# A change to a kernel

A Trainium2 kernel in raw Bass. Each change is traced through the code before it is run; then its result is given, and at the end why.

## The inputs

From the reference program:

~~~python
kernel_name = 'mk_perceiver_d1_seqx_r4_c85bb1'
~~~

The reference program's inputs, by name, type and shape:

~~~text
x: float32 [32, 64, 512]
ctx_2048: float32 [32, 256, 512]
mask_BxSx4224_bf0: bool [32, 64, 1056]
L0_xattn_wq: float32 [512, 512]
L0_xattn_wk: float32 [512, 512]
L0_xattn_wv: float32 [512, 512]
L0_xattn_wo: float32 [512, 512]
L0_attn_W_Q: float32 [16, 512, 128]
L0_attn_b_Q: float32 [16, 128]
L0_attn_W_K: float32 [16, 512, 128]
L0_attn_b_K: float32 [16, 128]
L0_attn_W_V: float32 [16, 512, 128]
L0_attn_b_V: float32 [16, 128]
L0_attn_W_O: float32 [16, 128, 512]
L0_attn_b_O: float32 [512]
L0_ffn_gate_up_packed: int32 [2816, 64]
L0_ffn_gate_up_scales: float16 [4, 2816]
L0_ffn_down_packed: int32 [512, 176]
L0_ffn_down_scales: float16 [11, 512]
~~~

## The kernel

This version passes the check below. Parts that the changes do not touch are left out, as marked.

~~~python
from contextlib import ExitStack
import concourse.bass as bass
from concourse import mybir
F32 = mybir.dt.float32
F16 = mybir.dt.float16
I32 = mybir.dt.int32
ALU = mybir.AluOpType
ACT = mybir.ActivationFunctionType
P = 128
B, S, D = 32, 64, 512
KV = 256
TOK = B * S
TILE = 512
NT = TOK // TILE
TT = TILE // P
KD = D // P
HEADS, DH = 16, 128
HALF = DH // 2
PAIRS = HEADS // 2
FF = 1408
FB = FF // P
LN_EPS = 1e-5
RMS_EPS = 1e-6
LOWEST = -3.0e38
XS = 2.0 ** 8
WS = 2.0 ** 11
AS = 2.0 ** 6
XATTN_SCALE = float(D) ** -0.5
HEAD_SCALE = float(DH) ** -0.5
RSQRT_MAGIC = 0x5F3759DF
class Banks:
    def __init__(self, nc, ctx, name, before, body):
        self.filled = [ctx.enter_context(nc.semaphore(f"{name}_bank{b}_filled")) for b in range(8)]
        self.moved = [ctx.enter_context(nc.semaphore(f"{name}_bank{b}_moved")) for b in range(8)]
        self.ahead, self.uses, self.at = [0] * 8, [0] * 8, {}
        for unit, bank in before:
            self.at["before", unit] = (bank, self.ahead[bank])
            self.ahead[bank] += 1
        for unit, bank in body:
            self.at["body", unit] = (bank, self.uses[bank])
            self.uses[bank] += 1
    def place(self, t, unit):
        if t is None:
            return self.at["before", unit]
        bank, k = self.at["body", unit]
        return bank, t * self.uses[bank] + (self.ahead[bank] + k)
    def bank(self, t, unit):
        return self.place(t, unit)[0]
    def wait_room(self, pe, t, unit):
        bank, earlier = self.place(t, unit)
        if not (isinstance(earlier, int) and earlier == 0):
            pe.wait_ge(self.moved[bank], earlier)
    def wait_filled(self, eng, t, unit):
        bank, earlier = self.place(t, unit)
        eng.wait_ge(self.filled[bank], earlier + 1)
    def wait_moved(self, eng, t, unit):
        bank, earlier = self.place(t, unit)
        eng.wait_ge(self.moved[bank], earlier + 1)
    def before(self, t, unit):
        bank, k = self.at["body", unit]
        behind = self.ahead[bank] + k + 1 - self.uses[bank]
        assert behind >= 0
        return bank, t * self.uses[bank] + behind
    def wait_filled_before(self, eng, t, unit):
        bank, count = self.before(t, unit)
        eng.wait_ge(self.filled[bank], count)
    def wait_moved_before(self, eng, t, unit):
        bank, count = self.before(t, unit)
        eng.wait_ge(self.moved[bank], count)
    def fills(self, ins, t, unit):
        ins.then_inc(self.filled[self.bank(t, unit)], 1)
    def moves(self, ins, t, unit):
        ins.then_inc(self.moved[self.bank(t, unit)], 1)
ROOT_STEPS = 2 + 9
RMS_STEPS = 1 + ROOT_STEPS
def inverse_root(dve, stat, done):
    var, half, y, y2 = stat["var"], stat["half"], stat["y"], stat["y2"]
    done(dve.tensor_scalar(half[:, :], var[:, :].bitcast(I32), 1, None, ALU.logical_shift_right))
    done(dve.tensor_scalar(y[:, :].bitcast(I32), half[:, :], -1, RSQRT_MAGIC, ALU.mult, ALU.add))
    for _ in range(3):
# ... lines 81 to 87 stand in the diff
        dve.wait_ge(step, t * steps + n[0])
        if not isinstance(t, int):
            dve.nop(nofuse=True)
    def done(ins, wait=True):
        ins.then_inc(step, 1)
        n[0] += 1
        if wait:
            all_done()
    if 1 in parts:
        for i in range(blocks):
# ... lines 98 to 118 stand in the diff
        (lh, ll), (rh, rl) = left[i], right[i]
        pe.matmul(out, lh, rh, start=(first and i == 0), stop=False)
        pe.matmul(out, lh, rl, start=False, stop=False)
        last = pe.matmul(out, ll, rh, start=False, stop=(final and i == k - 1))
    return last
def stat_buffers(sb):
    return {"six": sb("ln_six", [P, TT, 6], F32), "meanvar": sb("ln_meanvar", [P, TT, 2], F32),
            "var": sb("ln_var", [P, TT], F32), "half": sb("ln_half", [P, TT], I32),
            "y": sb("ln_y", [P, TT], F32), "y2": sb("ln_y2", [P, TT], F32)}
HALF_TILE = 2 * P
NH = TOK // HALF_TILE
def xattn_phase(nc, psum, ident, x_rows, ctx_kv, ctx_t, wq, wk, wv, wo, own_new, identity, x1_rows, w_hi, w_lo, w_rows, xn, stat,
                head_weights, hqk_hi, hqk_lo, mask_loaded_x1_stored):
    with ExitStack() as ctx:
        def sb(name, shape, dt):
            return ctx.enter_context(nc.sbuf_tensor("xa_" + name, shape, dt))
        def sem(name):
            return ctx.enter_context(nc.semaphore("xa_" + name))
        xt_hi, xt_lo = sb("xt_hi", [P, 2, KD, HALF_TILE], F16), sb("xt_lo", [P, 2, KD, HALF_TILE], F16)
        q_t, k_t = sb("q_t", [P, 2, KD, HALF_TILE], F32), sb("k_t", [P, 2, KD, HALF_TILE], F32)
        v_new = sb("v_new", [P, 2, D], F32)
        kv = sb("kv", [P, 2, 4, D], F32)
# ... lines 141 to 149 left out
        rows_loaded = [sem("rows0_loaded"), sem("rows1_loaded")]
        x_loaded, res_loaded = [sem("x0_loaded"), sem("x1_loaded")], [sem("res0_loaded"), sem("res1_loaded")]
        first_x1_loaded = sem("first_x1_loaded")
        kv_loaded, kv_t_loaded = [sem(f"kv{p}_loaded") for p in range(2)], [sem(f"kv_t{p}_loaded") for p in range(2)]
        w_hi_done, w_lo_done = sem("w_hi_done"), sem("w_lo_done")
        head_hi_done, head_lo_done = sem("head_hi_done"), sem("head_lo_done")
        ln_step, xn_ready, xt_hi_done = sem("ln_step"), sem("xn_ready"), sem("xt_hi_done")
        x1_ln_step, x1_ready = sem("x1_ln_step"), sem("x1_ready")
        low_top_ready, exp_done = sem("low_top_ready"), sem("exp_done")
        inv_ready, att_hi_done = sem("inv_ready"), sem("att_hi_done")
        identity_loaded = sem("identity_loaded")
        x1_stored = [sem("even_x1_stored"), sem("odd_x1_stored")]
        turn_x = [(("x", i), 6 + i) for i in range(2)]
        before = turn_x + [(("q", i), 2 + i) for i in range(2)] + [(("k", i), 6 + i) for i in range(2)] + \
# ... lines 164 to 169 left out
        banks = Banks(nc, ctx, "xa", before, body)
# ... lines 171 to 176 left out
        def psum_of(t, unit, n=512):
            return psum[:, banks.bank(t, unit), 0:n]
        def rows_of(tensor, first, n):
            return tensor[first:first + n, :].rearrange("(b p) d -> p b d", p=P)
        def block_of(i):
            return slice(i * P, (i + 1) * P)
        block = ctx.enter_context(nc.Block())
        @block.sync
        def _(sp):
            def load_x(j):
                sp.dma_start(xn[:, 2 * (j % 2):2 * (j % 2) + 2, :], rows_of(x_rows, j * HALF_TILE, HALF_TILE)).then_inc(x_loaded[j % 2], 16)
            def load_weight(i, w):
                sp.dma_start(w_rows[:, i % 2, :].rearrange("p (b d) -> p b d", d=D), rows_of(w, 0, D)).then_inc(rows_loaded[i % 2], 16)
# ... lines 190 to 216 left out
            for j in range(NH):
                last_tile = j == NH - 1
# ... lines 219 to 256 left out
        def _(pe):
            def turn_xn(j):
                pe.wait_ge(xn_ready, 2 * j + 2)
                for i in range(2):
                    t, unit = turned(j, i)
                    banks.wait_room(pe, t, unit)
                    for k in range(2):
                        for b in range(2):
                            last = pe.transpose(psum[:, banks.bank(t, unit), (2 * k + b) * P:(2 * k + b + 1) * P],
                                                xn[:, 2 * (j % 2) + b, block_of(2 * i + k)], ident[:, :])
                    banks.fills(last, t, unit)
# ... lines 268 to 347 left out
            for j in range(NH):
                last_tile = j == NH - 1
# ... lines 350 to 379 left out
        def _(act):
# ... lines 381 to 391 left out
            def move_qk(j, w, i):
                t, unit = made(j, "qk"[w], i)
                to = (q_t, k_t)[w]
# ... lines 395 to 412 left out
            for j in range(NH):
                last_tile = j == NH - 1
# ... lines 415 to 443 left out
            def normalize(j):
                dve.wait_ge(x_loaded[j % 2], 16 * (j // 2 + 1))
                at = slice(2 * (j % 2), 2 * (j % 2) + 2)
                layernorm(dve, j, xn[:, at, :], xn[:, at, :], stat, ln_step, xn_ready, blocks=2)
# ... lines 448 to 509 left out
                    banks.moves(dve.scalar_tensor_tensor(att_lo[:, p, :, :].rearrange("p a b -> p (a b)"), psum_of(j, ("turn", p)), AS,
                                                         att_hi[:, p, :, :].rearrange("p a b -> p (a b)"), ALU.mult, ALU.subtract),
                                j, ("turn", p))
# ... lines 513 to 533 left out
    def bank(self, unit):
        return self.where[unit][0]
    def earlier(self, runs, unit):
        bank, count = self.where[unit]
# ... lines 538 to 541 left out
    def wait_room(self, pe, runs, unit):
        n = self.earlier(runs, unit)
        if not (isinstance(n, int) and n == 0):
            pe.wait_ge(self.moved[self.bank(unit)], n)
    def wait_filled(self, eng, runs, unit):
        eng.wait_ge(self.filled[self.bank(unit)], self.earlier(runs, unit) + 1)
    def wait_moved(self, eng, runs, unit):
        eng.wait_ge(self.moved[self.bank(unit)], self.earlier(runs, unit) + 1)
    def fills(self, ins, unit):
        ins.then_inc(self.filled[self.bank(unit)], 1)
    def moves(self, ins, unit):
        ins.then_inc(self.moved[self.bank(unit)], 1)
# ... lines 554 to 557 left out
        flat = hqk_lo[:, :, :].rearrange("p a n -> p (a n)")
        at = [0]
# ... lines 560 to 563 left out
        self.x2 = hqk_hi[:, :, :].rearrange("p a n -> p (a n)").bitcast(F32).rearrange("p (b d) -> p b d", d=D)
# ... lines 565 to 586 left out
        last = pe.matmul(out, z_lo[:, i, at], wo_hi[:, head, :], start=False, stop=(head == HEADS - 1))
# ... lines 588 to 591 left out
def heads_phase(nc, psum, ident, x1_rows, xn, stat, head_weights, hqk_hi, hqk_lo, w_rows, b_q, b_k, b_v,
                rope_cos, rope_sin, causal, w_o, wo_hi, wo_lo, z_scratch, first_z, x1_stored, small_loaded_z_stored,
                early, early_sems, b_o, shifts, gu_scales, gu_codes):
    with ExitStack() as ctx:
        def sb(name, shape, dt):
            return ctx.enter_context(nc.sbuf_tensor("hd_" + name, shape, dt))
        def sem(name):
            return ctx.enter_context(nc.semaphore("hd_" + name))
# ... lines 600 to 602 left out
        xt_hi, xt_lo = sb("xt_hi", [P, KD, TILE], F16), sb("xt_lo", [P, KD, TILE], F16)
# ... lines 604 to 619 left out
        ln_step, xn_ready, xt_hi_done = sem("ln_step"), sem("xn_ready"), sem("xt_hi_done")
# ... lines 621 to 624 left out
        banks = Sections(nc, ctx, "hd", {
            "turn": [(("x", k), k) for k in range(KD)],
            "proj": [(("q", 0), 0), (("q", 1), 1), (("k", 0), 2), (("k", 1), 3), (("v", 0), 6), (("v", 1), 7)],
            "att": [("scores", 4), ("probs", 5), (("z", 0), 0), (("z", 1), 1)],
            "last": [("last_scores", 2), ("last_probs", 3), (("last_z", 0), 0), (("last_z", 1), 1)] +
                    [(("merge", i), MERGE_BANKS[0] + i) for i in range(TT)],
        })
        def psum_of(unit):
            return psum[:, banks.bank(unit), :]
# ... lines 634 to 654 left out
            def tile(t, last_tile):
                step(Step(t * PAIRS, t + 1, 0, 1, first_of=None if last_tile else t))
                on_the_side(t, last_tile)
                with eng.Fori(1, PAIRS - 1) as n:
                    step(Step(t * PAIRS + n, t + 1, n, n + 1))
                if not last_tile:
                    step(Step(t * PAIRS + (PAIRS - 1), t + 1, PAIRS - 1, 0, turn_next=True))
# ... lines 662 to 667 left out
        def _(sp):
# ... lines 669 to 699 left out
            def step(s):
# ... lines 701 to 718 left out
        def _(pool):
            def step(s):
# ... lines 721 to 737 left out
        def _(pe):
            def turn_xn(runs, nth):
                if nth is not None:
                    pe.wait_ge(xn_ready, nth * TT)
                for k in range(KD):
                    banks.wait_room(pe, runs, ("x", k))
                    for i in range(TT):
                        last = pe.transpose(psum_of(("x", k))[:, i * P:(i + 1) * P], xn[:, i, k * P:(k + 1) * P], ident[:, :])
                    banks.fills(last, ("x", k))
# ... lines 747 to 750 left out
            def project(s, w, half):
                unit = ("qk"[w], half)
                banks.wait_room(pe, s.runs_proj, unit)
                pair = s.next_pair
# ... lines 755 to 760 left out
            def step(s):
# ... lines 762 to 825 left out
        def _(act):
            def first_halves(runs):
                for k in range(KD):
                    banks.wait_filled(act, runs, ("x", k))
                    act.activation(xt_hi[:, k, :], psum_of(("x", k)), ACT.Copy).then_inc(xt_hi_done, 1)
            first_halves({})
            for k in range(KD):
                if k >= 2:
                    act.wait_ge(loaded[k % 2], 16)
                act.activation(wv_hi[:, k, :], w_rows[:, k % 2, :], ACT.Copy, scale=WS).then_inc(w_hi_done, 1)
            def step(s):
                if s.turn_next:
                    first_halves(s.runs_turn)
                if s.att:
                    act.wait_ge(low_top_ready, s.a + 1)
                    for n in range(SEQS):
                        last = act.activation(probs[:, n, :], probs[:, n, :], ACT.Exp, bias=low_top[:, n:n + 1],
                                              scale=HEAD_SCALE, accum_out=total[:, n:n + 1])
# ... lines 844 to 850 left out
                    for h in range(2):
# ... lines 852 to 855 left out
                        act.activation(z_hi[:, h, :], psum_of((s.z, h)), ACT.Identity,
                                       bias=bias_v[:, bass.ds(s.pair * 2 + h, 1)]).then_inc(z_hi_done, 1)
                if s.proj:
                    for half in range(2):
                        unit = ("v", half)
                        banks.wait_filled(act, s.runs_proj, unit)
                        banks.moves(act.activation(v[:, 2 * half:2 * half + 2, :].rearrange("p i d -> p (i d)"), psum_of(unit), ACT.Copy,
                                                   scale=AS / (XS * WS)), unit)
            act.wait_ge(bias_scaled, 2)
            act.wait_ge(zeros_set, 1)
            def on_the_side(t, last_tile):
                act.wait_ge(loaded[0], t * 16 + 32)
                act.activation(w_rows[:, 0, :], w_rows[:, 0, :], ACT.Copy, scale=WS).then_inc(wo_scaled, 1)
                act.wait_ge(wo_scaled, t + 1)
                act.activation(wo_hi[:, bass.ds(t * 4, 4), :].rearrange("p n m -> p (n m)"), w_rows[:, 0, :],
                               ACT.Copy).then_inc(wo_hi_done, 1)
            for_each_step(nc.scalar, on_the_side, step)
        @block.vector
        def _(dve):
            def second_halves(runs, nth):
                for k in range(KD):
                    dve.wait_ge(xt_hi_done, nth * KD + (k + 1))
                    banks.moves(dve.tensor_tensor(xt_lo[:, k, :], psum_of(("x", k)), xt_hi[:, k, :], ALU.subtract), ("x", k))
            second_halves({}, 0)
            for k in range(KD):
                dve.wait_ge(w_hi_done, k + 1)
                dve.scalar_tensor_tensor(wv_lo[:, k, :], w_rows[:, k % 2, :], WS, wv_hi[:, k, :],
                                         ALU.mult, ALU.subtract).then_inc(w_lo_done, 1)
            dve.wait_ge(small_loaded_z_stored, 16 * HEADS_SMALL)
            dve.tensor_scalar(bias[:, :, :, :].rearrange("p a b q -> p (a b q)"), bias[:, :, :, :].rearrange("p a b q -> p (a b q)"),
                              XS * WS, None, ALU.mult).then_inc(bias_scaled, 1)
            dve.tensor_scalar(bias_v[:, :], bias_v[:, :], AS, None, ALU.mult).then_inc(bias_scaled, 1)
            dve.wait_ge(bias_scaled, 2)
            dve.memset(probs_t[:, :, :, :], 0.0).then_inc(zeros_set, 1)
            def by_sequence(ap):
                return ap.rearrange("p (s n) -> p s n", n=S)
            def table(t):
# ... lines 893 to 899 stand in the diff
                    banks.wait_filled(dve, s.runs_proj, unit)
                    for tab, slot in (first, second):
                        last = dve.scalar_tensor_tensor(by_sequence(products[:, w, slot, :]), by_sequence(psum_of(unit)),
                                                        bias[:, w, half, bass.ds(s.next_pair, 1)], table(tab), ALU.add, ALU.mult)
                    banks.moves(last, unit)
                banks.wait_moved(dve, s.runs_proj, ("qk"[w], 1))
                dve.tensor_tensor(rotated[HALF:P, w, 0, :], products[0:HALF, w, 1, :], products[0:HALF, w, 3, :], ALU.add)
                dve.tensor_tensor(rotated[0:HALF, w, 1, :], products[HALF:P, w, 0, :], products[HALF:P, w, 2, :],
                                  ALU.subtract).then_inc(added_dve, 1)
            def step(s):
                if s.turn_next:
                    second_halves(s.runs_turn, s.turns)
                if s.att:
                    banks.wait_filled(dve, s.runs_scores, s.scores)
                    dve.nop(nofuse=True)
                    for n in range(SEQS):
                        last = dve.tensor_tensor_reduce(probs[:, n, :], psum_of(s.scores)[:, n * S:(n + 1) * S], mask[:, :], 1.0, LOWEST,
                                                        ALU.add, ALU.max, top[:, n:n + 1])
                    banks.moves(last, s.scores)
                    banks.wait_moved(dve, s.runs_scores, s.scores)
                    dve.tensor_scalar(low_top[:, :], top[:, :], -HEAD_SCALE, None, ALU.mult).then_inc(low_top_ready, 1)
# ... lines 921 to 923 left out
                    dve.tensor_tensor(probs[:, :, :], probs[:, :, :], inv_total[:, :].unsqueeze(2).broadcast_to([P, SEQS, S]),
                                      ALU.mult).then_inc(probs_ready, 1)
# ... lines 926 to 939 left out
FS = 2.0 ** 6
HS = 1.0 / FS
FP4_AS_F16 = 2.0 ** 14
GU = 2 * FF
# ... lines 944 to 954 left out
def merge_phase(nc, psum, z_scratch, x1_rows, wo_hi, wo_lo, gu_codes, down_codes, down_scales,
                first_z, z_stored, early, early_sems, xn, stat, gu, gu_scale, down_hi, down_lo):
    with ExitStack() as ctx:
        def sb(name, shape, dt):
            return ctx.enter_context(nc.sbuf_tensor("mg_" + name, shape, dt))
        def sem(name):
            return ctx.enter_context(nc.semaphore("mg_" + name))
        z_pairs, x2 = (first_z, early.second_z), early.x2
# ... lines 963 to 969 left out
        gu_loaded = [sem("gu0_loaded"), sem("gu1_loaded")]
        down_loaded, step, gu_decoded = sem("down_loaded"), sem("step"), sem("gu_decoded")
        hi_done, lo_done, value_ready = sem("hi_done"), sem("lo_done"), sem("value_ready")
        x1_loaded, x1_ready = sem("x1_loaded"), sem("x1_ready")
        z_loaded = [sem("z0_loaded"), sem("z1_loaded")]
        z_used = [sem("z0_used"), sem("z1_used")]
        merged, added, ln_step, xn_ready = sem("merged"), sem("added"), sem("ln_step"), sem("xn_ready")
# ... lines 977 to 980 left out
        jobs = []
# ... lines 982 to 988 left out
        def _(sp):
# ... lines 990 to 1020 left out
        def _(pool):
# ... lines 1022 to 1031 left out
        def _(pe):
# ... lines 1033 to 1048 left out
        def _(act):
            for n, (_, _, _, hi, _) in enumerate(jobs):
                act.wait_ge(value_ready, n + 1)
                act.activation(hi, value[:, n % 2, 0:hi.shape[-1]], ACT.Copy).then_inc(hi_done, 1)
        @block.vector
        def _(dve):
            steps = [0]
            def last(ins):
                steps[0] += 1
                ins.then_inc(step, 1)
                dve.wait_ge(step, steps[0])
# ... lines 1060 to 1078 left out
            def decode(job):
# ... lines 1080 to 1083 left out
                c, bit, scale, hi, lo = jobs[job]
# ... lines 1085 to 1094 left out
                dve.scalar_tensor_tensor(value[:, job % 2, 0:w], as_f16, FP4_AS_F16 * FS, scale, ALU.mult, ALU.mult).then_inc(value_ready, 1)
            def add(t, i):
# ... lines 1097 to 1101 left out
                dve.wait_ge(x1_ready, b + 1)
                dve.scalar_tensor_tensor(x2[:, b, :], psum[:, bank_of(t, i), :], ZW_UNSCALE, x2[:, b, :], ALU.mult, ALU.add).then_inc(added, 1)
            pieces = len(gu_jobs) + len(jobs)
            share = -(-pieces // (NT * TT))
            for b in range(NT * TT):
                for n in range(b * share, min((b + 1) * share, pieces)):
                    if n < len(gu_jobs):
                        decode_gu(n)
                    else:
                        decode(n - len(gu_jobs))
                add(b // TT, b % TT)
# ... lines 1113 to 1119 stand in the diff
        def sem(name):
            return ctx.enter_context(nc.semaphore("ff_" + name))
        UNITS, SLOTS = 2 * FB, 5
        xt_hi, xt_lo = sb("xt_hi", [P, KD, TILE], F16), sb("xt_lo", [P, KD, TILE], F16)
        part = sb("part", [P, SLOTS, 2, TILE], F32)
        gate = sb("gate", [P, 2, TILE], F32)
# ... lines 1126 to 1317 stand in the diff
    z = nc.dram_tensor("z_scratch", (2, HEADS, DH, TOK), F16).ap()
    with ExitStack() as ctx:
        psum = ctx.enter_context(nc.psum_tensor("psum", [P, 8, 512], F32))
        ident = ctx.enter_context(nc.sbuf_tensor("ident", [P, P], F32))
        x1_stored, z_stored = ctx.enter_context(nc.semaphore("x1_stored")), ctx.enter_context(nc.semaphore("z_stored"))
        def sb(name, shape, dt):
            return ctx.enter_context(nc.sbuf_tensor(name, shape, dt))
        wo_hi, wo_lo = sb("wo_hi", [P, HEADS, D], F16), sb("wo_lo", [P, HEADS, D], F16)
        xn, stat = sb("xn", [P, TT, D], F32), stat_buffers(sb)
        w_rows = sb("w_rows", [P, 2, HEADS * DH], F32)
        first_z = tuple(w_rows[:, i, :].bitcast(F16).rearrange("p (h t) -> p h t", t=TILE) for i in range(2))
        hqk_hi, hqk_lo = sb("hqk_hi", [P, 2 * KD, HEADS * DH], F16), sb("hqk_lo", [P, 2 * KD, HEADS * DH], F16)
        early, early_sems = Early(hqk_hi, hqk_lo), EarlySems(nc, ctx)
        xattn_phase(nc, psum, ident, x.rearrange("b s d -> (b s) d"), ctx_2048, ctx_t, wq, wk, wv, wo,
                    own_new, identity, x1, wo_hi, wo_lo, w_rows, xn, stat, head_weights, hqk_hi, hqk_lo, x1_stored)
        heads_phase(nc, psum, ident, x1, xn, stat, head_weights, hqk_hi, hqk_lo, w_rows, b_q, b_k, b_v,
                    rope_cos, rope_sin, causal, w_o, wo_hi, wo_lo, z, first_z, x1_stored, z_stored,
                    early, early_sems, b_o, shifts, gu_scales, gu_codes)
        gu, gu_scale = sb("gu", [P, KD, GU], F16), sb("gu_scale", [P, 2 * FB * KD], F32)
# ... lines 1337 to 1346 stand in the diff
def _constants():
    import numpy as np
    own_new = np.zeros((P, KV + P), np.float32)
    at = np.arange(P)
    own = at[:, None] // S == at[None, :] // S
    own_new[:, KV:] = np.where(own, 0.0, -1.0e30)
    causal = np.where(at[None, :S] <= at[:, None] % S, 0.0, -1.0e30).astype(np.float32)
    inv_freq = (1.0 / np.float32(10000.0) ** (np.arange(0, DH, 2, dtype=np.float32) / np.float32(DH))).astype(np.float32)
    freqs = np.outer(inv_freq, np.arange(S, dtype=np.float32)).astype(np.float32)
    unscale = np.float32(1.0 / (XS * WS))
    rope = {f"rope_{f.__name__}": np.tile(f(freqs).astype(np.float32) * unscale, (2, 1)) for f in (np.cos, np.sin)}
# ... lines 1358 to 1361 left out
    at = np.arange(P)
# ... lines 1363 to 1396 left out
def kernel(**inputs):
# ... lines 1398 to 1403 left out
    for name, a in [(n, _laid_out(n, inputs)) for n in _INS] + list(_constants().items()):
        a = _np.ascontiguousarray(a)
        arrays[f"in_{name}_dram"] = a
        args.append(nc.dram_tensor(f"in_{name}_dram", a.shape, _mybir.dt.from_np(a.dtype), kind="ExternalInput").ap())
# ... lines 1408 to 1411 left out
~~~

## The check

Each version is built for the chip and then run in the instruction-level simulator with its race detector on. The run must end, and the outputs must be finite and agree with the reference within bounds. A version can fail by a data race, a semaphore race, a deadlock, NaN or inf, wrong values, a read of memory that it has not written, or a refusal by the build. The simulator fills memory that was never written with NaN and refuses most reads of bytes that still belong to an earlier tile. The race detector takes semaphore waits and drains, with what follows from them, as order. Queue order serves between TensorE's matmuls and transposes, except in the row-tile case below; on another engine it does not order a compute instruction's write after an earlier compute instruction's read, whatever the distance. It also counts as data races, when nothing orders them, two engines on one PSUM bank and 32-partition quadrant, reads included; two matmuls from different row tiles of one tiling mode into one bank and quadrant; and two Pool instructions in which different Q7 cores both read or both write the same 16 partitions, the cores being counted from each operand's start partition. A wait on an engine's compute instruction covers its earlier compute instructions. Most reads of SBUF or PSUM bytes last written under another tensor's name are refused, padding included.

## Change 1, to the kernel above

~~~diff
--- before.py
+++ after.py
@@ -81,7 +81,7 @@
         done(dve.tensor_tensor(y2[:, :], y[:, :], y[:, :], ALU.mult))
         done(dve.scalar_tensor_tensor(y2[:, :], y2[:, :], -0.5, var[:, :], ALU.mult, ALU.mult))
         done(dve.scalar_tensor_tensor(y[:, :], y2[:, :], 1.5, y[:, :], ALU.add, ALU.mult))
-def layernorm(dve, t, src, dst, stat, step, ready, by_code=False, parts=(1, 2), blocks=TT):
+def layernorm(dve, t, src, dst, stat, step, ready, by_code=False, parts=(1, 2, 3), blocks=TT):
     n = [0]
     steps = 2 * blocks + 1 + ROOT_STEPS + 1
     def all_done():
@@ -98,21 +98,22 @@
             done(dve.bn_stats(stat["six"][:, i, :], src[:, i, :]), wait=(i == blocks - 1))
         for i in range(blocks):
             done(dve.bn_aggr(stat["meanvar"][:, i, :], stat["six"][:, i, :]), wait=(i == blocks - 1))
-    if 2 not in parts:
+    now = {k: v[:, 0:blocks] for k, v in stat.items() if k not in ("six", "meanvar")}
+    y = now["y"]
+    if 2 in parts:
+        n[0] = 2 * blocks
+        done(dve.tensor_scalar(now["var"], stat["meanvar"][:, 0:blocks, 1], LN_EPS, None, ALU.add))
+        inverse_root(dve, now, done)
+        done(dve.tensor_scalar(y, y, XS, None, ALU.mult))
+        assert n[0] == steps
+    if 3 not in parts:
         return
-    n[0] = 2 * blocks
-    now = {k: v[:, 0:blocks] for k, v in stat.items() if k not in ("six", "meanvar")}
-    done(dve.tensor_scalar(now["var"], stat["meanvar"][:, 0:blocks, 1], LN_EPS, None, ALU.add))
-    inverse_root(dve, now, done)
-    y = now["y"]
-    done(dve.tensor_scalar(y, y, XS, None, ALU.mult))
     for i in range(blocks):
         to, from_ = dst[:, i, :], src[:, i, :]
         if by_code:
             to = to.rearrange("p (g j w) -> p g j w", g=KD, j=8)
             from_ = from_.rearrange("p (g w j) -> p g j w", g=KD, j=8)
         dve.tensor_scalar(to, from_, stat["meanvar"][:, i, 0:1], y[:, i:i + 1], ALU.subtract, ALU.mult).then_inc(ready, 1)
-    assert n[0] == steps
 def three_passes(pe, out, left, right, first=True, final=True):
     k = len(left)
     for i in range(k):
@@ -893,7 +894,7 @@
                 return t[:, :].unsqueeze(1).broadcast_to([P, TILE // S, S])
             def on_the_side(t, last_tile):
                 if not last_tile:
-                    layernorm(dve, t, xn, xn, stat, ln_step, xn_ready, parts=(2,))
+                    layernorm(dve, t, xn, xn, stat, ln_step, xn_ready, parts=(2, 3))
             def rotate(s, w):
                 for half, (first, second) in enumerate((((cos, 0), (sin, 1)), ((sin, 2), (cos, 3)))):
                     unit = ("qk"[w], half)
@@ -1113,7 +1114,7 @@
                 if b == TT - 1:
                     dve.wait_ge(added, TT)
                     layernorm(dve, 0, x2[:, 0:TT, :], xn, stat, ln_step, xn_ready, by_code=True)
-def ffn_phase(nc, psum, ident, x2, xn, stat, gu, gu_scale, down_hi, down_lo, h_hi, h_lo, result, out_rows):
+def ffn_phase(nc, psum, ident, x2, xn, stat, gu, gu_scale, down_hi, down_lo, h_pairs, result, junk, out_rows):
     with ExitStack() as ctx:
         def sb(name, shape, dt):
             return ctx.enter_context(nc.sbuf_tensor("ff_" + name, shape, dt))
@@ -1126,192 +1127,242 @@
         hidden = sb("hidden", [P, 2, TILE], F32)
         squares = sb("squares", [P, TT], F32)
         rms = {k: sb("rms_" + k, [P, TT], I32 if k == "half" else F32) for k in ("var", "half", "y", "y2")}
-        ln_step, xn_ready, xt_hi_done, out_stored = sem("ln_step"), sem("xn_ready"), sem("xt_hi_done"), sem("out_stored")
+        ln_step, xn_ready, xt_hi_done = sem("ln_step"), sem("xn_ready"), sem("xt_hi_done")
+        out_stored = [sem("out0_stored"), sem("out1_stored")]
         h_hi_done, h_lo_done = sem("h_hi_done"), sem("h_lo_done")
         squares_done, rms_step = sem("squares_done"), sem("rms_step")
         summed, silu_done, hidden_done = sem("summed"), sem("silu_done"), sem("hidden_done")
-        warm = [(("warm", i), i) for i in range(4)]
-        turn = [(("x", k), 4 + k) for k in range(KD)]
-        hid = [((u, g), (4 + 4 * u + g) % 8) for u in range(UNITS) for g in range(KD)]
-        banks = Banks(nc, ctx, "ff", warm + turn, hid + [(("y", i), i) for i in range(TT - 1)] + turn + [(("y", TT - 1), TT - 1)])
-        def psum_of(t, unit):
-            return psum[:, banks.bank(t, unit), :]
+        early, late = range(FB - 2), range(FB - 2, FB)
+        jobs = [(i, b) for i in (0, 1) for b in early] + [(i, b) for i in (0, 1) for b in late] + [(i, b) for i in (2, 3) for b in range(FB)]
+        pair = len(jobs) // 2
+        def jobs_at(t):
+            if t == NT - 1:
+                return [jobs], None
+            first = pair if t == 0 else len(early)
+            per_unit = [0] * UNITS
+            if first < pair:
+                for n in range(pair - first):
+                    per_unit[n // 2] += 1
+                start = -(-(pair - first) // 2) + 3
+                spaces = [start + n // 2 for n in range(pair)]
+            else:
+                spaces = [3 + n * (UNITS - 4) // pair for n in range(pair)]
+            for u in spaces:
+                per_unit[u] += 1
+            at, split = first, []
+            for n in per_unit:
+                split.append(jobs[at:at + n])
+                at += n
+            assert at == len(jobs)
+            return [jobs[0:first]], split
+        def block_done_before(t, i):
+            _, split = jobs_at(t)
+            if split is None:
+                return None
+            for u in range(UNITS):
+                if (i, FB - 1) in split[u]:
+                    return u
+            return -1
+        ROTATE = 6
+        in_order = [("x", 0, k) for k in range(KD)]
+        for t in range(NT):
+            in_order += [("p", t, u, g) for u in range(UNITS) for g in range(KD)]
+            if t < NT - 1:
+                in_order += [("x", t + 1, k) for k in range(KD)]
+        placed = [(unit, n % ROTATE) for n, unit in enumerate(in_order)]
+        placed += [(("y", t, i), i - 2 if t == NT - 1 and i >= 2 else ROTATE + i % 2) for t in range(NT) for i in range(TT)]
+        banks = Banks(nc, ctx, "ff", placed, [])
+        def psum_of(unit):
+            return psum[:, banks.bank(None, unit), :]
         def block_of(i):
             return slice(i * P, (i + 1) * P)
         def scale_of(u, g):
             at = (u % 2 * FB + u // 2) * KD + g
             return gu_scale[:, at:at + 1]
+        def slot_of(t, u):
+            return (t * UNITS + u) % SLOTS
         block = ctx.enter_context(nc.Block())
         @block.sync
         def _(sp):
-            with nc.sync.Fori(0, NT) as t:
-                for first, n in ((0, TT - 1), (TT - 1, 1)):
-                    banks.wait_moved(sp, t, ("y", first + n - 1))
-                    sp.nop(nofuse=True)
-                    sp.dma_start(out_rows[bass.ds(t * TILE + first * P, n * P), :].rearrange("(b p) d -> p b d", p=P),
-                                 result[:, first:first + n, :]).then_inc(out_stored, 16)
-            sp.wait_ge(out_stored, 32 * NT)
+            for t in range(NT):
+                for p in range(2):
+                    for i in (2 * p, 2 * p + 1):
+                        banks.wait_moved(sp, None, ("y", t, i))
+                    first = t * TILE + 2 * p * P
+                    sp.dma_start(out_rows[first:first + 2 * P, :].rearrange("(b p) d -> p b d", p=P),
+                                 result[:, 2 * p:2 * p + 2, :]).then_inc(out_stored[p], 16)
+            for p in range(2):
+                sp.wait_ge(out_stored[p], 16 * NT)
         @block.gpsimd
         def _(pool):
-            with nc.gpsimd.Fori(0, NT) as t:
+            for t in range(NT):
                 for b in range(FB + 2):
                     for u in (2 * b, 2 * b + 1) if b < FB else ():
                         for g in (2, 3):
-                            banks.wait_moved(pool, t, (u, g))
-                            pool.nop(nofuse=True)
-                        pool.tensor_tensor(part[:, u % SLOTS, 0, :], part[:, u % SLOTS, 0, :], part[:, u % SLOTS, 1, :],
-                                           ALU.add).then_inc(summed, 1)
+                            banks.wait_moved(pool, None, ("p", t, u, g))
+                        slot = slot_of(t, u)
+                        pool.tensor_tensor(part[:, slot, 0, :], part[:, slot, 0, :], part[:, slot, 1, :], ALU.add).then_inc(summed, 1)
                     if b >= 2:
-                        pool.wait_ge(h_hi_done, t * FB + (b - 1))
-                        pool.tensor_tensor(h_lo[:, b - 2, :], hidden[:, b % 2, :], h_hi[:, b - 2, :], ALU.subtract).then_inc(h_lo_done, 1)
+                        n = t * FB + b - 2
+                        pool.wait_ge(h_hi_done, n + 1)
+                        h_hi, h_lo = h_pairs[t % 2]
+                        pool.tensor_tensor(h_lo[:, b - 2, :], hidden[:, n % 2, :], h_hi[:, b - 2, :], ALU.subtract).then_inc(h_lo_done, 1)
         @block.tensor
         def _(pe):
-            def turn_xn(t, nth):
-                if t is not None:
-                    pe.wait_ge(xn_ready, nth * TT)
+            def turn_xn(t):
+                if t:
+                    pe.wait_ge(xn_ready, t * TT)
                 for k in range(KD):
-                    banks.wait_room(pe, t, ("x", k))
+                    unit = ("x", t, k)
+                    banks.wait_room(pe, None, unit)
                     for i in range(TT):
-                        last = pe.transpose(psum_of(t, ("x", k))[:, block_of(i)], xn[:, i, block_of(k)], ident[:, :])
-                    banks.fills(last, t, ("x", k))
-            turn_xn(None, 0)
-            for unit, _ in warm:
-                last = pe.transpose(psum_of(None, unit)[:, 0:P], ident[:, :], ident[:, :])
-                banks.fills(last, None, unit)
-            def tile(t, last_tile):
-                for k in range(KD):
-                    banks.wait_moved_before(pe, t, ("x", k))
-                for u in range(UNITS):
-                    first = u % 2 * FF + u // 2 * P
-                    for g in range(KD):
-                        banks.wait_room(pe, t, (u, g))
-                        pe.matmul(psum_of(t, (u, g)), gu[:, g, first:first + P], xt_hi[:, g, :], start=True, stop=False)
-                        last = pe.matmul(psum_of(t, (u, g)), gu[:, g, first:first + P], xt_lo[:, g, :], start=False, stop=True)
-                        banks.fills(last, t, (u, g))
-                def down(i, blocks):
-                    unit = ("y", i)
-                    if 0 in blocks:
-                        banks.wait_room(pe, t, unit)
-                    for b in blocks:
-                        if i == 0:
-                            pe.wait_ge(h_lo_done, t * FB + (b + 1))
-                        last = three_passes(pe, psum_of(t, unit), [(h_hi[:, b, block_of(i)], h_lo[:, b, block_of(i)])],
-                                            [(down_hi[:, b, :], down_lo[:, b, :])], first=(b == 0), final=(b == FB - 1))
-                    if FB - 1 in blocks:
-                        banks.fills(last, t, unit)
-                for blocks in (range(FB - 2), range(FB - 2, FB)):
-                    down(0, blocks)
-                    down(1, blocks)
-                for i in range(2, TT):
-                    if i == TT - 1 and not last_tile:
-                        turn_xn(t, t + 1)
-                    down(i, range(FB))
-            with nc.tensor.Fori(0, NT - 1) as t:
-                tile(t, False)
-            tile(NT - 1, True)
+                        last = pe.transpose(psum_of(unit)[:, block_of(i)], xn[:, i, block_of(k)], ident[:, :])
+                    banks.fills(last, None, unit)
+            def gate_up(t, u):
+                first = u % 2 * FF + u // 2 * P
+                for g in range(KD):
+                    unit = ("p", t, u, g)
+                    if u == 0:
+                        banks.wait_moved(pe, None, ("x", t, g))
+                    banks.wait_room(pe, None, unit)
+                    pe.matmul(psum_of(unit), gu[:, g, first:first + P], xt_hi[:, g, :], start=True, stop=False)
+                    banks.fills(pe.matmul(psum_of(unit), gu[:, g, first:first + P], xt_lo[:, g, :], start=False, stop=True), None, unit)
+            def down(t, i, b):
+                unit = ("y", t, i)
+                h_hi, h_lo = h_pairs[t % 2]
+                if b == 0:
+                    banks.wait_room(pe, None, unit)
+                if i == 0:
+                    pe.wait_ge(h_lo_done, t * FB + b + 1)
+                last = three_passes(pe, psum_of(unit), [(h_hi[:, b, block_of(i)], h_lo[:, b, block_of(i)])],
+                                    [(down_hi[:, b, :], down_lo[:, b, :])], first=(b == 0), final=(b == FB - 1))
+                if b == FB - 1:
+                    banks.fills(last, None, unit)
+            turn_xn(0)
+            for u in range(UNITS):
+                gate_up(0, u)
+            for t in range(NT):
+                (alone,), beside = jobs_at(t)
+                for i, b in alone:
+                    down(t, i, b)
+                if beside is not None:
+                    turn_xn(t + 1)
+                    for u in range(UNITS):
+                        gate_up(t + 1, u)
+                        for i, b in beside[u]:
+                            down(t, i, b)
         @block.scalar
         def _(act):
             def first_halves(t):
                 for k in range(KD):
-                    banks.wait_filled(act, t, ("x", k))
-                    act.activation(xt_hi[:, k, :], psum_of(t, ("x", k)), ACT.Copy).then_inc(xt_hi_done, 1)
-            first_halves(None)
-            for i, (unit, _) in enumerate(warm):
-                banks.wait_filled(act, None, unit)
-                banks.moves(act.activation(squares[:, i:i + 1], psum_of(None, unit)[:, 0:1], ACT.Copy), None, unit)
-            def tile(t, last_tile):
-                def scale_groups(u):
-                    if u >= SLOTS:
-                        b = (u - SLOTS) // 2
-                        act.wait_ge(hidden_done if u % 2 == 0 else silu_done, t * FB + (b + 1))
-                        act.nop(nofuse=True)
-                    for g in range(2):
-                        banks.wait_filled(act, t, (u, g))
-                        banks.moves(act.activation(part[:, u % SLOTS, g, :], psum_of(t, (u, g)), ACT.Copy, scale=scale_of(u, g)), t, (u, g))
-                def silu(b):
-                    if b >= 2:
-                        act.wait_ge(hidden_done, t * FB + (b - 1))
-                        act.nop(nofuse=True)
-                    act.wait_ge(summed, t * UNITS + (2 * b + 1))
-                    act.activation(gate[:, b % 2, :], part[:, 2 * b % SLOTS, 0, :], ACT.Silu, scale=1.0 / XS).then_inc(silu_done, 1)
+                    banks.wait_filled(act, None, ("x", t, k))
+                    act.activation(xt_hi[:, k, :], psum_of(("x", t, k)), ACT.Copy).then_inc(xt_hi_done, 1)
+            def scale_groups(t, u):
+                m = t * UNITS + u
+                if m >= SLOTS:
+                    act.wait_ge(hidden_done if u % 2 == 0 else silu_done, (m - SLOTS) // 2 + 1)
+                for g in range(2):
+                    unit = ("p", t, u, g)
+                    banks.wait_filled(act, None, unit)
+                    banks.moves(act.activation(part[:, slot_of(t, u), g, :], psum_of(unit), ACT.Copy, scale=scale_of(u, g)), None, unit)
+            def silu(t, b):
+                n = t * FB + b
+                if n >= 2:
+                    act.wait_ge(hidden_done, n - 1)
+                act.wait_ge(summed, t * UNITS + 2 * b + 1)
+                act.activation(gate[:, n % 2, :], part[:, slot_of(t, 2 * b), 0, :], ACT.Silu, scale=1.0 / XS).then_inc(silu_done, 1)
+            def hidden_hi(t, b):
+                n = t * FB + b
+                act.wait_ge(hidden_done, n + 1)
+                act.activation(h_pairs[t % 2][0][:, b, :], hidden[:, n % 2, :], ACT.Copy).then_inc(h_hi_done, 1)
+            def square(t, i):
+                if t:
+                    act.wait_ge(squares_done, (t - 1) * TT + i + 1)
+                banks.wait_filled(act, None, ("y", t, i))
+                act.activation(junk[:, i, :], psum_of(("y", t, i)), ACT.Square, accum_out=squares[:, i:i + 1]).then_inc(squares_done, 1)
+            for t in range(NT):
+                if t:
+                    for i in range(TT):
+                        if block_done_before(t - 1, i) == -1:
+                            square(t - 1, i)
+                first_halves(t)
                 for b in range(FB + 2):
                     if b < FB:
-                        scale_groups(2 * b)
+                        scale_groups(t, 2 * b)
                     if 1 <= b <= FB:
-                        silu(b - 1)
+                        silu(t, b - 1)
                     if b < FB:
-                        scale_groups(2 * b + 1)
+                        scale_groups(t, 2 * b + 1)
                     if b >= 2:
-                        act.wait_ge(hidden_done, t * FB + (b - 1))
-                        act.activation(h_hi[:, b - 2, :], hidden[:, b % 2, :], ACT.Copy).then_inc(h_hi_done, 1)
-                for i in range(TT):
-                    if i == TT - 1 and not last_tile:
-                        first_halves(t)
-                    banks.wait_filled(act, t, ("y", i))
-                    if i >= 2:
-                        act.wait_ge(squares_done, t * TT + (i - 1))
-                    act.activation(gate[:, i % 2, :], psum_of(t, ("y", i)), ACT.Square,
-                                   accum_out=squares[:, i:i + 1]).then_inc(squares_done, 1)
-                act.wait_ge(squares_done, t * TT + TT)
-                act.nop(nofuse=True)
-            with nc.scalar.Fori(0, NT - 1) as t:
-                tile(t, False)
-            tile(NT - 1, True)
+                        hidden_hi(t, b - 2)
+                    if t and b < FB:
+                        for i in range(TT):
+                            if block_done_before(t - 1, i) in (2 * b - 1, 2 * b):
+                                square(t - 1, i)
+            for i in range(TT):
+                square(NT - 1, i)
         @block.vector
         def _(dve):
-            def second_halves(t, nth):
+            def second_halves(t):
                 for k in range(KD):
-                    dve.wait_ge(xt_hi_done, nth * KD + (k + 1))
-                    banks.moves(dve.tensor_tensor(xt_lo[:, k, :], psum_of(t, ("x", k)), xt_hi[:, k, :], ALU.subtract), t, ("x", k))
-            second_halves(None, 0)
-            def tile(t, first_tile, last_tile):
-                def scale_and_add(u):
-                    for g in (2, 3):
-                        banks.wait_filled(dve, t, (u, g))
-                        banks.wait_moved(dve, t, (u, g - 2))
-                        dve.nop(nofuse=True)
-                        to = part[:, u % SLOTS, g - 2, :]
-                        banks.moves(dve.scalar_tensor_tensor(to, psum_of(t, (u, g)), scale_of(u, g), to, ALU.mult, ALU.add), t, (u, g))
-                def gated(b):
-                    dve.wait_ge(summed, t * UNITS + (2 * b + 2))
-                    dve.nop(nofuse=True)
-                    if b >= 2:
-                        dve.wait_ge(h_lo_done, t * FB + (b - 1))
-                        dve.nop(nofuse=True)
-                    dve.wait_ge(silu_done, t * FB + (b + 1))
-                    dve.scalar_tensor_tensor(hidden[:, b % 2, :], part[:, (2 * b + 1) % SLOTS, 0, :], HS / XS, gate[:, b % 2, :],
-                                             ALU.mult, ALU.mult).then_inc(hidden_done, 1)
+                    unit = ("x", t, k)
+                    dve.wait_ge(xt_hi_done, t * KD + k + 1)
+                    banks.moves(dve.tensor_tensor(xt_lo[:, k, :], psum_of(unit), xt_hi[:, k, :], ALU.subtract), None, unit)
+            def scale_and_add(t, u):
+                for g in (2, 3):
+                    unit = ("p", t, u, g)
+                    banks.wait_filled(dve, None, unit)
+                    banks.wait_moved(dve, None, ("p", t, u, g - 2))
+                    to = part[:, slot_of(t, u), g - 2, :]
+                    banks.moves(dve.scalar_tensor_tensor(to, psum_of(unit), scale_of(u, g), to, ALU.mult, ALU.add), None, unit)
+            def gated(t, b):
+                n = t * FB + b
+                dve.wait_ge(summed, t * UNITS + 2 * b + 2)
+                if n >= 2:
+                    dve.wait_ge(h_lo_done, n - 1)
+                dve.wait_ge(silu_done, n + 1)
+                dve.scalar_tensor_tensor(hidden[:, n % 2, :], part[:, slot_of(t, 2 * b + 1), 0, :], HS / XS, gate[:, n % 2, :],
+                                         ALU.mult, ALU.mult).then_inc(hidden_done, 1)
+            def normalize(t, parts):
+                if 1 in parts:
+                    for k in range(KD):
+                        banks.wait_filled(dve, None, ("x", t - 1, k))
+                layernorm(dve, t - 1, x2[:, t * TT:(t + 1) * TT, :], xn, stat, ln_step, xn_ready, by_code=True, parts=parts)
+            def finish(t, p):
+                at = slice(2 * p, 2 * p + 2)
+                dve.wait_ge(squares_done, t * TT + 2 * p + 2)
+                n = [(2 * t + p) * RMS_STEPS]
+                def done(ins):
+                    ins.then_inc(rms_step, 1)
+                    n[0] += 1
+                    dve.wait_ge(rms_step, n[0])
+                done(dve.tensor_scalar(rms["var"][:, at], squares[:, at], 1.0 / D, RMS_EPS, ALU.mult, ALU.add))
+                inverse_root(dve, {k: v[:, at] for k, v in rms.items()}, done)
+                if t:
+                    dve.wait_ge(out_stored[p], 16 * t)
+                for i in (2 * p, 2 * p + 1):
+                    unit = ("y", t, i)
+                    banks.moves(dve.scalar_tensor_tensor(result[:, i, :], psum_of(unit), rms["y"][:, i:i + 1], x2[:, t * TT + i, :],
+                                                         ALU.mult, ALU.add), None, unit)
+            for t in range(NT):
+                if t and block_done_before(t - 1, 1) == -1:
+                    finish(t - 1, 0)
+                second_halves(t)
                 for b in range(FB + 1):
-                    if b < FB:
-                        scale_and_add(2 * b)
-                        scale_and_add(2 * b + 1)
+                    for u in (2 * b, 2 * b + 1) if b < FB else ():
+                        scale_and_add(t, u)
+                        if t:
+                            for p in range(2):
+                                if block_done_before(t - 1, 2 * p + 1) in (u - 1, u) and (u % 2 == 0):
+                                    finish(t - 1, p)
                     if b:
-                        gated(b - 1)
-                if not last_tile:
-                    layernorm(dve, t, x2[:, bass.ds(t * TT + TT, TT), :], xn, stat, ln_step, xn_ready, by_code=True)
-                    second_halves(t, t + 1)
-                for part_, blocks in enumerate((range(TT - 1), range(TT - 1, TT))):
-                    at = slice(blocks.start, blocks.stop)
-                    dve.wait_ge(squares_done, t * TT + blocks.stop)
-                    dve.nop(nofuse=True)
-                    n = [part_ * RMS_STEPS]
-                    def done(ins):
-                        ins.then_inc(rms_step, 1)
-                        n[0] += 1
-                        dve.wait_ge(rms_step, t * (2 * RMS_STEPS) + n[0])
-                    done(dve.tensor_scalar(rms["var"][:, at], squares[:, at], 1.0 / D, RMS_EPS, ALU.mult, ALU.add))
-                    inverse_root(dve, {k: v[:, at] for k, v in rms.items()}, done)
-                    if part_ == 0 and not first_tile:
-                        dve.wait_ge(out_stored, t * 32)
-                        dve.nop(nofuse=True)
-                    for i in blocks:
-                        banks.moves(dve.scalar_tensor_tensor(result[:, i, :], psum_of(t, ("y", i)), rms["y"][:, i:i + 1],
-                                                             x2[:, bass.ds(t * TT + i, 1), :].rearrange("p a d -> p (a d)"),
-                                                             ALU.mult, ALU.add), t, ("y", i))
-            tile(0, True, False)
-            with nc.vector.Fori(1, NT - 1) as t:
-                tile(t, False, False)
-            tile(NT - 1, False, True)
+                        gated(t, b - 1)
+                    if 0 < t < NT - 1 and b in (1, 2, 3):
+                        normalize(t + 1, (b,))
+                if t == 0:
+                    normalize(1, (1, 2, 3))
+            for p in range(2):
+                finish(NT - 1, p)
 def whole_kernel(nc, x, ctx_2048, ctx_t, wq, wk, wv, wo, head_weights, b_q, b_k, b_v, w_o, b_o, gu_codes, gu_scales, down_codes,
                  down_scales, identity, own_new, causal, rope_cos, rope_sin, shifts, out):
     x1 = nc.dram_tensor("x1_scratch", (TOK, D), F32).ap()
@@ -1337,10 +1388,12 @@
         down_hi, down_lo = sb("down_hi", [P, FB, D], F16), sb("down_lo", [P, FB, D], F16)
         merge_phase(nc, psum, z, x1, wo_hi, wo_lo, gu_codes, down_codes, down_scales,
                     first_z, z_stored, early, early_sems, xn, stat, gu, gu_scale, down_hi, down_lo)
+        def halves_in(*tensors):
+            return tuple(a[:, 0:FB * TILE].rearrange("p (b t) -> p b t", t=TILE) for a in tensors)
         flat = hqk_lo[:, :, :].rearrange("p a n -> p (a n)")
-        h_hi, h_lo = (flat[:, i * FB * TILE:(i + 1) * FB * TILE].rearrange("p (b t) -> p b t", t=TILE) for i in range(2))
-        result = w_rows[:, 0, :].rearrange("p (b d) -> p b d", d=D)
-        ffn_phase(nc, psum, ident, early.x2, xn, stat, gu, gu_scale, down_hi, down_lo, h_hi, h_lo, result, out.rearrange("b s d -> (b s) d"))
+        h_pairs = (halves_in(flat, flat[:, FB * TILE:]), halves_in(*(w[:, :, :].rearrange("p a n -> p (a n)") for w in (wo_hi, wo_lo))))
+        result, junk = (w_rows[:, i, :].rearrange("p (b d) -> p b d", d=D) for i in range(2))
+        ffn_phase(nc, psum, ident, early.x2, xn, stat, gu, gu_scale, down_hi, down_lo, h_pairs, result, junk, out.rearrange("b s d -> (b s) d"))
 _INS = ["x", "ctx_2048", "ctx_t", "L0_xattn_wq", "L0_xattn_wk", "L0_xattn_wv", "L0_xattn_wo",
         "head_weights", "L0_attn_b_Q", "L0_attn_b_K", "L0_attn_b_V", "L0_attn_W_O", "L0_attn_b_O",
         "L0_ffn_gate_up_packed", "L0_ffn_gate_up_scales", "L0_ffn_down_packed", "L0_ffn_down_scales"]
~~~

### Trace

1. The hunks in order.
 - `layernorm`: `parts` becomes (1, 2, 3). Part 2 makes the root, part 3 writes `dst`.
 - Heads `on_the_side`: `parts=(2, 3)`.
 - `ffn_phase` signature and body: unrolled tiles, `jobs_at`, `block_done_before`, six rotating banks 0–5 plus banks 6/7 for y, `out_stored` split in two, global slots `slot_of`, alternating `h_pairs`, squares into `junk`, and `square`, `finish` and `normalize` placed between units.
 - `whole_kernel`: `h_pairs` from `hqk_lo` and `wo_hi`/`wo_lo`; `junk` is `w_rows[:, 1]`.

2. `layernorm`. With blocks=4, `steps` = 8+1+11+1 = 21. Part 1 counts 8, part 2 starts at 8 and adds 1+11+1 = 13, giving 21, so the assert holds. Part 3 increments only `ready`. A later `bn_aggr` rewrites `meanvar` after the wait on the last `bn_stats`, which covers the earlier part-3 reads. Heads (2, 3) issues the same instructions as the old (2,). Calls in left-out lines are not visible.

3. Storage. `hqk_lo` has 16384 fp16 per partition and needs 2 × 5632 = 11264. `wo_hi` and `wo_lo` have 8192 each and need 5632. `junk` is 2048 fp32 = 4 × 512. The FFN writes all of these under the owners' names before reading them. No new tensor is allocated. This place is sound.

4. Job lists. FB=11, UNITS=22, NT=4. `jobs` has 18+4+22 = 44 entries, `pair` = 22.
 - t=0: first=22, so `alone` holds indices 0–21, which include (0,10) at 19 and (1,10) at 21. The rest sit at units 3..20; (2,10) lands at 11 and (3,10) at 20.
 - t=1, 2: first=9; 13 jobs in units 0–6, with (0,10) at unit 5 and (1,10) at 6; then units 10–20, with (2,10) at 15 and (3,10) at 20.
 - t=3: all alone.
 So `block_done_before(0, 0)` and `block_done_before(0, 1)` return -1; no other call for t=0, 1 or 2 does.

5. Banks. x and p rotate over 0–5: x(0) takes banks 0–3, p(0,0,0) bank 4, p(0,0,2) bank 0 after x(0,0) is moved. Every use waits for all earlier moves of its bank, so with one move per unit the `moved` counts are serial. Bank 6 should run y(0,0), y(0,2), y(1,0)…, with y(0,2) waiting for `moved[6]` ≥ 1 and y(1,0) for ≥ 2. The last tile puts y(3,2) and y(3,3) in banks 0 and 1 after every p. The argument needs exactly one move per unit.

6. Slots. For m ≥ 5, `scale_groups` waits on the reader of unit m-5: at t=1, u=0, m=22 waits `hidden_done` ≥ 9, the gated reader of unit 17. 22 units per tile keep parity, and `hidden`, `gate` and `h_lo` waits use the global n. `xt_hi` is rewritten only after the x(t) transposes, which follow all of gate_up(t-1) on TensorE. Closed.

7. Does each `square` and `finish` run once? ScalarE, t=1, before `first_halves(1)`: `if block_done_before(t - 1, i) == -1: square(t - 1, i)` issues square(0,0) and square(0,1). Then in the b loop, `if block_done_before(t - 1, i) in (2 * b - 1, 2 * b)`: at b=0 the tuple is (-1, 0). The value is -1, so the test is true for i=0 and i=1, and both squares are issued a second time, after `scale_groups(1, 1)`.

8. VectorE, t=1. `if t and block_done_before(t - 1, 1) == -1: finish(t - 1, 0)` issues finish(0,0). After `scale_and_add(1, 0)` the test is `in (u - 1, u) and (u % 2 == 0)` with u=0: -1 is in (-1, 0) and 0 is even, so finish(0,0) is issued again. For t=2 and 3 the value for i=1 is 6, met only at u=6, so those run once.

9. Are the repeated squares ordered? Their waits: `if t:` is skipped for t=0, and `filled[6]` ≥ 1 is long met. Against the first finish(0,0) they are ordered, since p(1,0,0) needs x(1,0) moved, which follows that finish on VectorE. Against the repeated finish(0,0): it waits `squares_done` ≥ 2, already met by the first pair. `scale_and_add(1, 0)` waits on ScalarE's moves of p(1,0,0) and p(1,0,1), which precede the repeated squares in the queue. Nothing makes VectorE wait for the repeated squares.

10. In the other direction, the repeated squares come after ScalarE's `scale_groups(1, 1)`, which depends on unit 1's matmuls and on `silu_done`, not on the second finish. So the ScalarE write of `squares[:, 0:1]` and the VectorE read of `squares[:, at]` in `rms["var"]` are unordered. The ScalarE Square reads of banks 6 and 7 and the VectorE `scalar_tensor_tensor` reads of `psum_of(unit)` there are unordered too; two engines on one bank and quadrant is a conflict even for reads, as the PSUM page of the Trainium skill states.

11. Inside the second finish, `n` restarts at 0 and `rms_step` already stands at 12, so the waits for 1..12 all pass at once. The `var` write and the shift reading it, and every later root step, then have no effective wait between them. The VectorE page of the Trainium skill says the drain does not make a same-engine read-after-write safe. A second unordered chain results, on every schedule.

12. Later effects. `squares_done` gains 2, so finish(0,1)'s wait for 4 can be met before square 3 is written; `moved[6]` and `moved[7]` gain one each, so y(1,0) can enter bank 6 too early, and SP can store early. `result[:, 0]` is also rewritten while SP's store of it may be running, since `if t:` skips the `out_stored` wait at t=0. These come after the accesses of steps 10 and 11.

13. Weighing. The layouts and loop counts hold, but the value -1 matches the tuple at the first trip and repeats square and finish for tile 0. The earliest certain consequence is unordered access to `squares`, the `rms` buffers and banks 6/7; shifted semaphore counts and possible unwritten reads of `squares` follow later. The forecast is a data race.

Verdict before the run: it fails with a data race (chance of passing: 4 in 100).

### Result

The version failed with a data race.

~~~text
RaceCondition: Single-core race (core 0)
READ(ff_rms_var) without proper synchronization with prior op WRITE(ff_rms_var) which is DVE instruction #1869, but this READ is only synchronized with DVE instructions through #1866.
Prior Instruction I-10141 : DVE TensorScalarPtr wait:S[ff_squares_done]>=2 out=[dt.float32@ff_rms_var_set:[[4, 128], [1, 2]]] in=[dt.float32@ff_squares_set:[[4, 128], [1, 2]], 0.001953125, 0.000001] op0=AluOpType.mult reverse0=False op1=AluOpType.add reverse1=False apply_transpose=False is_tensor_scalar_addr=False is_scalar_tensor_tensor=False is_tensor_tensor_scan=False negate_second_output=False  update:S[ff_rms_step]++1
Current Instruction I-10143 : DVE TensorScalarPtr wait:S[ff_rms_step]>=1 out=[dt.int32@ff_rms_half_set:[[4, 128], [1, 2]]] in=[dt.int32@ff_rms_var_set:[[4, 128], [1, 2]], 1] op0=AluOpType.logical_shift_right reverse0=False op1=AluOpType.bypass reverse1=False apply_transpose=False is_tensor_scalar_addr=False is_scalar_tensor_tensor=False is_tensor_tensor_scan=False negate_second_output=False  update:S[ff_rms_step]++1
~~~

## Trying a fix

Steps 7, 8 and 11 hold this fault: I-10141 and I-10143 open the repeated finish(0,0), where `ff_rms_step` >= 1 is already met, so the wait covers DVE only through #1866, not #1869. Both interval tests, ScalarE's and VectorE's, must reject -1.

~~~diff
--- before.py
+++ after.py
@@ -1298,5 +1298,5 @@
                     if t and b < FB:
                         for i in range(TT):
-                            if block_done_before(t - 1, i) in (2 * b - 1, 2 * b):
+                            if block_done_before(t - 1, i) in range(max(0, 2 * b - 1), 2 * b + 1):
                                 square(t - 1, i)
             for i in range(TT):
@@ -1354,5 +1354,5 @@
                         if t:
                             for p in range(2):
-                                if block_done_before(t - 1, 2 * p + 1) in (u - 1, u) and (u % 2 == 0):
+                                if u % 2 == 0 and block_done_before(t - 1, 2 * p + 1) in range(max(0, u - 1), u + 1):
                                     finish(t - 1, p)
                     if b:
~~~

At b=0 and u=0 the ranges now hold only 0, so -1 matches just the early branch; each square and finish runs once, and `squares_done`, `rms_step` and the bank counts agree with their waits. Later trips are unchanged: tiles 1 and 2 square at b=3, 8 and 10 and finish at u=6 and 20. No storage is added. The remaining risk is a hidden ordering fault or a cyclic wait in later tiles, but the recounted waits close. Chance of passing: 90 in 100.

The patched version passed the check.

The run confirms that the patch cures the fault in the simulator; the patched version was not run on a chip. The #1866 in the message is how far all of VectorE's waits together reach; the wait for `ff_rms_step` >= 1 alone covers only the `var` write of the first finish(0,0) and what precedes it. Rejecting -1 leaves `square` and `finish` to the early branch alone for blocks 0 and 1 of tile 0. Nothing of the change is given up and no wait is added. Both edits ran together, so neither is proven alone. The printed code shows no third window test to mend.

## Why change 1 failed

The rule is that a wait for at least a count, once earlier increments have reached that count, orders the work behind those increments but not work that increments the semaphore later. The drain between VectorE instructions does not stand in for the missing wait. Before the change each tile ran its squares and both root parts once, at fixed places, with waits counted from `t * (2 * RMS_STEPS)`.

Results on a chip could be wrong. For the `var` pair a stale value would likely equal the first pass's. But the repeated work also leaves banks 6 and 7 read by two engines unordered, which the PSUM page calls a collision when the reads meet at the same time, and lifts `squares_done` and the `moved` counts too early (not run).

The trace in hindsight. The forecast was right. Steps 8 and 11 decided it, and step 7 holds for the ScalarE twin. Step 2 left calls in omitted lines open; the patched version shows them harmless to this check. The result settles which unordered access is reported first: the `var` read of step 11, rather than the `squares` or bank pairs of step 10. Those pairs and the shifted counts of step 12 are not shown by any run; the patched version has neither, since it issues each square and finish once.

To carry over. When work is placed by a computed position with a sentinel such as -1, run the first trip of each window test, since `u - 1` at u=0 equals it. A step repeated with a restarted counter then waits on values already reached.
